# A change to a kernel

A Trainium2 kernel in raw Bass. Each change is traced through the code before it is run; then its result is given, and at the end why.

## The inputs

From the reference program:

~~~python
kernel_name = 'mk_gnn_preln_d4_gnn_r32_9aa2c1'
~~~

The reference program's inputs, by name, type and shape:

~~~text
x: float32 [3125, 256]
src: int32 [50000]
dst: int32 [50000]
edge_attr_5: float32 [50000, 5]
edge_weight: float32 [50000]
L0_gnn_edge_rep: float32 [6250, 256]
L0_gnn_W1: float32 [512, 256]
L0_gnn_g1: float32 [256]
L0_gnn_b1: float32 [256]
L0_gnn_W2a: float32 [256, 512]
L0_gnn_g2a: float32 [512]
L0_gnn_b2a: float32 [512]
L0_gnn_W2b: float32 [512, 256]
L0_gnn_g2b: float32 [256]
L0_gnn_b2b: float32 [256]
L0_gnn_epsilon: float32 []
L1_gnn_lin0_w: float32 [256, 256]
L1_gnn_lin0_b: float32 [256]
L1_gnn_conv_w: float32 [3, 256, 256]
L2_gnn_weight: float32 [256, 256]
L2_gnn_attn_l: float32 [4, 64]
L2_gnn_attn_r: float32 [4, 64]
L3_gnn_W1: float32 [256, 256]
L3_gnn_b1: float32 [256]
L3_gnn_W2: float32 [256, 256]
L3_gnn_b2: float32 [256]
L3_gnn_wa1: float32 [256]
L3_gnn_ba1: float32 [1]
L3_gnn_wa2: float32 [256]
L3_gnn_ba2: float32 [1]
~~~

## The kernel

This version passes the check below. Parts that the changes do not touch are left out, as marked.

~~~python
from contextlib import ExitStack
import concourse.bass as bass
from concourse import mybir
ALU = mybir.AluOpType
ACT = mybir.ActivationFunctionType
F32 = mybir.dt.float32
I32 = mybir.dt.int32
AX_X = mybir.AxisListType.X
P = 128
N = 3125
E = 50000
H = 256
NT = -(-N // P)
NP = NT * P
LAST = N - (NT - 1) * P
BLK = 448
NB = -(-N // BLK)
LD = NB * BLK
JH = H // P
HALF = 7
CH = 392
ITER = CH // (2 * HALF)
NHALF = 2 * ITER
PER = -(-E // P)
LASTE = E - (P - 1) * PER
TC = CH + HALF
FIELDS = 7
BN_EPS = 1e-5
SPARE = NP * LD
MROWS = NP + P
COPIES = 3
HEADS = 4
OC = H // HEADS
XW = H + 2 * HEADS
GROUPS = ((0, 4), (4, 3))
RING = 3
RINGW = 4 * BLK
ALPHA = 0.9
VECS = (("g2a", 4), ("b2a", 4), ("g2b", 2), ("b2b", 2), ("lin0_b", 2), ("ab1", 2), ("wa1", 2))
V0 = {name: sum(n for _, n in VECS[:k]) for k, (name, _) in enumerate(VECS)}
LOADS = 6 + len(VECS) + 3
WP2 = 4
WTAIL = (CH - NHALF * WP2) // (2 * HALF)
assert WTAIL * 2 * HALF + NHALF * WP2 == CH
LAG = 3
NPAIR = -(-NT // 2)
LG = 5
def chain_per(c):
    return len([j for j in range(2 * HALF) if j % COPIES == c])
def chain_before(i, j):
    return chain_per(j % COPIES) * i + j // COPIES
def chain_total(c):
    return chain_per(c) * ITER
class Signal:
    def __init__(self, sem):
        self.sem, self.n, self.extra = sem, 0, 0
    def on(self, ins, by=1):
        ins.then_inc(self.sem, by)
        self.n += by
        return self.n + self.extra
def wait(eng, sem, value):
    if isinstance(value, int) and value <= 0:
        return
    eng.wait_ge(sem, value)
def loop(eng, count, body, signals=()):
    start = {s: s.n for s in signals}
    body(0)
    per = {s: s.n - start[s] for s in signals}
    with eng.Fori(1, count) as i:
        for s in signals:
            s.extra = per[s] * (i - 1)
        body(i)
    for s in signals:
        assert s.n == start[s] + 2 * per[s]
        s.extra = 0
        s.n = start[s] + per[s] * count
# ... lines 77 to 81 left out
    def add(stage, keys, who):
        plan.extend((stage, k, who) for k in keys)
# ... lines 84 to 108 left out
def gnn_kernel(nc, x, src, dst, edge_weight, edge_rep, W1, g1, b1, W2a, g2a, b2a, W2b, g2b, b2b,
# ... lines 110 to 117 left out
    with ExitStack() as ctx:
        def sb(name, shape, dt=F32):
            return ctx.enter_context(nc.sbuf_tensor(name, shape, dt))
        def sem(name):
            return ctx.enter_context(nc.semaphore(name))
        ctx.enter_context(nc.allow_non_contiguous_dma(reason="channel vectors onto partitions"))
        counts = nc.dram_tensor("counts", (SPARE + P, 1), F32).ap()
        weights = nc.dram_tensor("weights", (SPARE + P, 1), F32).ap()
        tab_p = nc.dram_tensor("tab_p", (NP, H), F32).ap()
        tab_q = nc.dram_tensor("tab_q", (NP, H), F32).ap()
        zbuf = nc.dram_tensor("zbuf", (P, CH, H), F32).ap()
        msum = [nc.dram_tensor(f"msum{c}", (MROWS, H), F32).ap() for c in range(COPIES)]
        tab_x = nc.dram_tensor("tab_x", (NP, XW), F32).ap()
        tab_l = nc.dram_tensor("tab_l", (NP, HEADS), F32).ap()
        counts_rows = counts[0:SPARE].rearrange("(r c) o -> r (c o)", c=LD)
        weights_rows = weights[0:SPARE].rearrange("(r c) o -> r (c o)", c=LD)
        W_ = NT * H
        reg = sb("reg", [P, 6 * W_])
        def view(at, *dims):
            n = 1
            for d in dims:
                n *= d
            v = reg[:, at:at + n]
            if len(dims) == 1:
                return v
            if len(dims) == 2:
                return v.rearrange("p (a b) -> p a b", a=dims[0])
            return v.rearrange("p (a b c) -> p a b c", a=dims[0], b=dims[1])
        RA, RB, RC, RD, RE, RF = (k * W_ for k in range(6))
        x_nat = view(RA, NT, H)
        g_nat = view(RB, NT, H)
        gT = view(RC, JH, NP)
        ring_t = sb("ring", [P, RING * RINGW])
        ring = [ring_t[:, k * RINGW:(k + 1) * RINGW] for k in range(RING)]
        at = RD
        gp = view(at, 2 * HALF, H); at += 2 * HALF * H
        gq = view(at, 2 * HALF, H); at += 2 * HALF * H
        zz = view(at, 2 * HALF, 2 * H); at += 4 * HALF * H
        table = view(at, TC, FIELDS); at += TC * FIELDS
        midx = view(at, TC).bitcast(I32); at += TC
        g1row = view(at, H); at += H
        b1row = view(at, H); at += H
        arow = view(at, H); at += H
        brow = view(at, H); at += H
        assert at <= 6 * W_
        zin = view(RD, 2 * HALF, H)
        mo = view(RD + 2 * HALF * H, 2 * HALF, H)
        p_nat, er_nat, erT = view(RD, NT, H), view(RE, NT, H), view(RF, JH, NP)
        mean_row = view(RE + TC, H)
        tmp_i = view(RE, TC).bitcast(I32)
        zeros = ring_t[:, 0:LD]
        raw_src = ring_t[:, LD:LD + PER].bitcast(I32)
        raw_dst = ring_t[:, LD + PER:LD + 2 * PER].bitcast(I32)
        raw_w = ring_t[:, LD + 2 * PER:LD + 3 * PER]
        at = LD + 3 * PER
        eqd = [ring_t[:, at + k * P:at + (k + 1) * P] for k in range(2)]; at += 2 * P
        eqp = [ring_t[:, at + k * P:at + (k + 1) * P] for k in range(2)]; at += 2 * P
        low = [ring_t[:, at + k * P:at + (k + 1) * P] for k in range(2)]; at += 2 * P
        junk = ring_t[:, at:at + P]; at += P
        assert at <= RING * RINGW
        uT, h2T, h3T = view(RD, JH, NP), view(RE, 2 * JH, NP), view(RD, JH, NP)
        xs, supT, x0T, dinv_row = view(RC, NT, H), view(RD, JH, NP), view(RE, JH, NP), view(RF, LD)
        xt_nat, xt_edge = view(RD, NT, XW), view(RD + NT * XW, NT, XW)
        mix = view(RD, NT, H)
        xiT, xj_nat, a1row = view(RD, JH, NP), view(RE, NT, H), view(RF, LD)
        att = [view(RD + k * RINGW, RINGW) for k in range(2)]
        xj_tmp, oT = view(RD, NT, H), view(RC, JH, NP)
        w1 = sb("w1", [P, 2 * JH, H])
        w2a = sb("w2a", [P, JH, 2 * H])
        w2b = sb("w2b", [P, 2 * JH, H])
        lin0 = sb("lin0", [P, JH, H])
        conv = sb("conv", [P, 3 * JH, H])
        gatw = sb("gatw", [P, JH, XW])
        w31 = sb("w31", [P, JH, H])
# ... lines 192 to 197 left out
        wcell = conv_flat[:, TC:2 * TC].bitcast(I32)
        ident = sb("ident", [P, P])
        ones = sb("ones", [P, P])
        cols = sb("cols", [P, P])
# ... lines 202 to 211 left out
        cell_f = sb("cell_f", [P, 2, HALF, 2])
        cell_ix = sb("cell_ix", [P, 2 * HALF], I32)
        w_vals = sb("w_vals", [P, 2 * HALF])
        w_ix = sb("w_ix", [P, 2 * HALF], I32)
        mslot = sb("mslot", [P, 2, HALF])
        m_ix = sb("m_ix", [P, 2 * HALF], I32)
        stats = sb("stats", [P, 28, 6])
        mv = sb("mv", [P, NT, 2])
        sc = sb("sc", [P, 4, NT])
        dinv = sb("dinv", [P, NT])
        a2 = sb("a2", [P, NT])
        epsc = sb("epsc", [P, 4])
        i_src = sb("i_src", [P, NT], I32)
        i_dst = sb("i_dst", [P, NT], I32)
        el = sb("el", [P, NT, HEADS])
        al = sb("al", [P, NT, HEADS])
        am = sb("am", [P, 2, NT])
        ps = [ctx.enter_context(nc.psum_tensor(f"ps{k}", [P, 512], F32)) for k in range(8)]
        memset_done = sem("memset_done")
        consts_ready = sem("consts_ready")
        raw_ready = sem("raw_ready")
        x_loaded = sem("x_loaded")
        er_loaded = sem("er_loaded")
        w_loaded = sem("w_loaded")
        w1_loaded = sem("w1_loaded")
        zeroed_c, zeroed_w, conv_loaded = sem("zeroed_c"), sem("zeroed_w"), sem("conv_loaded")
        pool_slots = sem("pool_slots")
        filled, drained_v, drained_a = sem("filled"), sem("drained_v"), sem("drained_a")
        drained = {"V": drained_v, "A": drained_a}
        ln_var, ln_std, ln_scale, ln_out = sem("ln_var"), sem("ln_std"), sem("ln_scale"), sem("ln_out")
        centred, tables_stored = sem("centred"), sem("tables_stored")
        prep_done, rows_ready, eq_ready, cnt_done, cell_ready = (
            sem("prep_done"), sem("rows_ready"), sem("eq_ready"), sem("cnt_done"), sem("cell_ready"))
        z_ready, sq_ready, stat_done = sem("z_ready"), sem("sq_ready"), sem("stat_done")
        gathered = [sem(f"gathered{k}") for k in range(2 * HALF)]
        count_added, weight_added = sem("count_added"), sem("weight_added")
        z_stored = [sem(f"z_stored{h}") for h in range(2)]
# ... lines 249 to 251 left out
        z_loaded = [sem(f"z_loaded{h}") for h in range(2)]
        affine, relu_done, m_rows, m_eq, m_sum, m_out, m_prep = (
            sem("affine"), sem("relu_done"), sem("m_rows"), sem("m_eq"), sem("m_sum"), sem("m_out"), sem("m_prep"))
        m_added = [sem(f"m_added{c}") for c in range(COPIES)]
        en_loaded, en_ready = sem("en_loaded"), sem("en_ready")
# ... lines 257 to 267 left out
        def nat(d, rows=NP):
            return d[0:(NT - 1) * P].rearrange("(t p) c -> p t c", p=P)
        def bcast(v, n):
            return v.unsqueeze(2).to_broadcast([v.shape[0], v.shape[1], n])
        def empty_bank(eng, g, also=()):
            eng.wait_ge(filled, g + 1)
            return ps[g % 8]
        def tiles_of(key, per):
            return range(key[-1] * per, min(NT, key[-1] * per + per))
        dense_last = {}
        passes = ["agg0", "agg10", "agg11", "agg12", "agg3"]
# ... lines 279 to 281 left out
        def tile_seq(pi, gi, t):
            return (pi * 2 + gi) * NT + t
        def uses_before(q):
            return q + 1 - (q + 1) // NT
        FIRST3 = tile_seq(4, 0, 0)
        def wait_tile_used(eng, q):
            if q >= FIRST3:
                eng.wait_ge(att_ready, q - FIRST3 + 1)
            elif q % NT == NT - 1:
                eng.wait_ge(filled, dense_last[q // NT // 2, q // NT % 2] + 1)
            else:
                eng.wait_ge(ring_used, uses_before(q))
        block = ctx.enter_context(nc.Block())
        @block.sync
        def _(sp):
# ... lines 297 to 307 left out
            def zero_matrix(m, done):
                rows = m[0:SPARE].rearrange("(t p c) o -> p t (c o)", p=P, c=LD)
                for t in range(NT):
                    sp.dma_start(rows[:, t, :], zeros[:, :]).then_inc(done, 16)
                sp.dma_start(m[SPARE:SPARE + P], zeros[:, 0:1]).then_inc(done, 16)
# ... lines 313 to 320 left out
            sp.wait_ge(row_free, 1)
            sp.dma_start(g1row, g1.unsqueeze(0).to_broadcast([P, H])).then_inc(late_rows, 16)
            sp.dma_start(b1row, b1.unsqueeze(0).to_broadcast([P, H])).then_inc(late_rows, 16)
            sp.dma_start(w2a[:, :, :], W2a.rearrange("(j p) n -> p j n", p=P)).then_inc(w_loaded, 16)
            sp.dma_start(w2b[:, :, :], W2b.rearrange("(j p) n -> p j n", p=P)).then_inc(w_loaded, 16)
# ... lines 326 to 329 left out
            for (name, n), v in zip(VECS, (g2a, b2a, g2b, b2b, lin0_b, ab1, wa1)):
                o = V0[name]
                sp.dma_start(vec[:, o:o + n], v.rearrange("(j p) -> p j", p=P)).then_inc(w_loaded, 16)
            sp.dma_start(epsc[:, 0:1], epsilon.unsqueeze(0).to_broadcast([P, 1])).then_inc(w_loaded, 16)
            sp.dma_start(epsc[:, 1:2], ba1.unsqueeze(0).to_broadcast([P, 1])).then_inc(w_loaded, 16)
            sp.dma_start(epsc[:, 2:3], ba2.unsqueeze(0).to_broadcast([P, 1])).then_inc(w_loaded, 16)
            for m in msum:
                rows = m.rearrange("(p a) c -> p (a c)", p=P)
# ... lines 338 to 341 left out
            def store_z(i):
                for h in range(2):
                    n = 2 * i + h
                    wait(sp, z_ready, HALF * (n + 1))
                    sp.dma_start(zbuf[:, bass.ds(HALF * n, HALF), :],
                                 zz[:, h * HALF:(h + 1) * HALF, 0:H]).then_inc(z_stored[h], 16)
# ... lines 348 to 352 left out
            def load_z(i):
                for h in range(2):
                    n = 2 * i + h
                    wait(sp, m_sum, HALF * (n - 1) if isinstance(n, int) else HALF * (n - 1))
                    sp.dma_start(zin[:, h * HALF:(h + 1) * HALF, :],
                                 zbuf[:, bass.ds(HALF * n, HALF), :]).then_inc(z_loaded[h], 16)
            loop(sp, ITER, load_z)
            for c in range(COPIES):
                sp.wait_ge(m_added[c], 16 * chain_total(c))
            sp.wait_ge(m_eq, CH)
            sp.wait_ge(m_out, CH)
            for c, r in enumerate((RB, RE, RF)):
                sp.dma_start(view(r, NT, H), msum[c][0:NP].rearrange("(t p) c -> p t c", p=P)).then_inc(en_loaded, 16)
            def stream(pi):
                rows = counts_rows if pi in (0, 4) else weights_rows
                for gi, (b0, nb) in enumerate(GROUPS):
                    for t in range(NT):
                        q = tile_seq(pi, gi, t)
                        if q == 0:
                            sp.wait_ge(count_added, 16 * CH)
                            sp.wait_ge(m_sum, CH)
                        if pi == 1 and gi == 0 and t == 0:
                            sp.wait_ge(weight_added, 16 * CH)
# ... lines 376 to 380 left out
            for pi in range(4):
                stream(pi)
                if pi == 0:
                    sp.wait_ge(filled, number["Q", (12,)] + 1)
                    sp.dma_start(attn[:, 0, :], attn_l.rearrange("h d -> (h d)").unsqueeze(0).to_broadcast([P, H])).then_inc(gat_loaded, 16)
                    sp.dma_start(attn[:, 1, :], attn_r.rearrange("h d -> (h d)").unsqueeze(0).to_broadcast([P, H])).then_inc(gat_loaded, 16)
            sp.wait_ge(drained_a, nth[number["xt", (NT - 1,)]])
            sp.dma_start(tab_x.rearrange("(t p) c -> p t c", p=P), xt_nat).then_inc(xt_stored, 16)
            sp.dma_start(tab_l.rearrange("(t p) c -> p t c", p=P), xt_nat[:, :, H:H + HEADS]).then_inc(xt_stored, 16)
            sp.wait_ge(filled, number["h3", (JH - 1, NB - 1)] + 1)
            sp.dma_start(ab2row, ab2.unsqueeze(0).to_broadcast([P, H])).then_inc(gat_loaded, 16)
            sp.dma_start(wa2row, wa2.unsqueeze(0).to_broadcast([P, H])).then_inc(gat_loaded, 16)
            stream(4)
            sp.wait_ge(out_ready, 1)
# ... lines 395 to 399 left out
        def _(pool):
            pool.memset(ident[:, :], 0.0).then_inc(consts_ready, 1)
            pool.memset(ones[:, :], 1.0).then_inc(consts_ready, 1)
            pool.wait_ge(consts_ready, 2)
            pool.affine_select(out=ident[:, :], in_=ident[:, :], compare_op=ALU.not_equal, fill=1.0,
                               base=0, pattern=[[-1, P]], channel_multiplier=1).then_inc(consts_ready, 1)
            pool.iota(cols[:, :], [[1, P]], base=0, channel_multiplier=0, allow_small_or_imprecise_dtypes=True).then_inc(consts_ready, 1)
            pool.affine_select(out=prior[:, :], in_=ones[:, :], compare_op=ALU.is_gt, fill=0.0,
                               base=0, pattern=[[-1, P]], channel_multiplier=1).then_inc(consts_ready, 1)
            pool.memset(rank[:, 0:1], 0.0).then_inc(consts_ready, 1)
            pool.iota(rank[:, 1:2], [[0, 1]], base=SPARE, channel_multiplier=1, allow_small_or_imprecise_dtypes=True).then_inc(consts_ready, 1)
            pool.iota(rank[:, 2:3], [[0, 1]], base=NP, channel_multiplier=1, allow_small_or_imprecise_dtypes=True).then_inc(consts_ready, 1)
            pool.wait_ge(tables_stored, 16 * 8)
            pool.wait_ge(zeroed_c, 16 * (NT + 1))
# ... lines 414 to 436 left out
            def weight_slots(o, w, n):
                pool.tensor_copy(w_vals[:, o:o + n], wval[:, bass.ds(w, n)])
                pool.wait_ge(slots.sem, slots.on(pool.tensor_copy(w_ix[:, o:o + n], wcell[:, bass.ds(w, n)])))
            def add_weights(o, w):
                wait(pool, weight_added, 16 * w)
                pool.sem_inc(pool_go, 1)
                pool.indirect_dma_start(
                    weights, bass.IndirectOffsetOnAxis(ap=w_ix[:, o:o + 1], axis=0),
                    w_vals[:, o:o + 1], None, compute_op=ALU.add,
                ).then_inc(weight_added, 16)
            pool.wait_ge(zeroed_w, 16 * (NT + 1 + 4 * COPIES))
            pool.wait_ge(cell_ready, NHALF + 1)
            def messages(i):
                for h in range(2):
# ... lines 451 to 458 left out
                    for k in range(HALF):
                        j = h * HALF + k
                        wait(pool, m_out, 2 * HALF * i + j + 1)
                        wait(pool, m_added[j % COPIES], 16 * chain_before(i, j))
                        pool.sem_inc(pool_go, 1)
# ... lines 464 to 470 left out
            def tail(i):
                for h in range(2):
                    w = NHALF * WP2 + HALF * (2 * i + h)
                    pool.wait_ge(weight_added, 16 * (w - HALF))
                    pool.sem_inc(pool_go, 1)
                    weight_slots(h * HALF, w, HALF)
                    for k in range(HALF):
                        add_weights(h * HALF + k, w + k)
# ... lines 479 to 494 left out
        def _(act):
            act_step = Signal(ctx.enter_context(nc.semaphore("act_step")))
            def emptied(ins):
                ins.then_inc(drained_a, 1)
            def layernorm(k):
                def apply(q):
                    act.wait_ge(ln_scale, k * (NT // LG) + q + 1)
                    for t in range(q * LG, (q + 1) * LG):
                        act.activation(g_nat[:, t, :], x_nat[:, t, :], ACT.Relu, bias=sc[:, 3, t:t + 1],
                                       scale=sc[:, 2, t:t + 1]).then_inc(ln_out, 1)
# ... lines 505 to 511 left out
            def copy_pairs(stage, dest):
                for g in range(-(-NT // 2)):
                    q = number[stage, (g,)]
                    bank = empty_bank(act, q)
                    ts = tiles_of((g,), 2)
                    emptied(act.activation(dest[:, ts[0]:ts[-1] + 1, :],
                                           bank[:, 0:len(ts) * H].rearrange("p (t c) -> p t c", c=H), ACT.Copy))
            layernorm(0)
            copy_pairs("P", p_nat)
            act.wait_ge(drained_v, nth[number["hT", (JH - 1, 6)]])
            copy_pairs("Q", g_nat)
            def squares(i):
                for h in range(2):
                    n = 2 * i + h
                    wait(act, stat_done, HALF * (n - 1))
                    for k in range(HALF):
                        j = h * HALF + k
                        wait(act, z_ready, 2 * HALF * i + j + 1)
                        act.activation(zz[:, j, H:2 * H], zz[:, j, 0:H], ACT.Square).then_inc(sq_ready, 1)
            loop(act, ITER, squares)
            act.wait_ge(bn_var, 1)
            act.activation(arow, arow, ACT.Sqrt).then_inc(bn_std, 1)
            act.wait_ge(deg_var, 1)
            act.activation(sc[:, 1, :], sc[:, 0, :], ACT.Sqrt).then_inc(deg_std, 1)
            def relu_half(n, h):
                wait(act, affine, n + 1)
                act.activation(zin[:, h * HALF:(h + 1) * HALF, :], zin[:, h * HALF:(h + 1) * HALF, :],
                               ACT.Relu).then_inc(relu_done, 1)
            def sums(i):
                for h in range(2):
                    n = 2 * i + h
                    for k in range(HALF):
                        j = h * HALF + k
                        c = 2 * HALF * i + j
                        wait(act, m_sum, c + 1)
                        wait(act, m_added[j % COPIES], 16 * (chain_before(i, j) + 1 - chain_per(j % COPIES)))
                        act.activation(mo[:, j, :], ps[5 + j % 2][:, 0:H], ACT.Copy).then_inc(m_out, 1)
                    if h == 0:
                        relu_half(n + 1, 1)
                    else:
                        relu_half(n + 1, 0)
            relu_half(0, 0)
            loop(act, ITER - 1, sums)
            i = ITER - 1
            for h in range(2):
                for k in range(HALF):
                    j = h * HALF + k
                    c = 2 * HALF * i + j
                    act.wait_ge(m_sum, c + 1)
                    act.wait_ge(m_added[j % COPIES], 16 * (chain_before(i, j) + 1 - chain_per(j % COPIES)))
                    act.activation(mo[:, j, :], ps[5 + j % 2][:, 0:H], ACT.Copy).then_inc(m_out, 1)
                if h == 0:
                    relu_half(NHALF - 1, 1)
            act.wait_ge(en_ready, 1)
            for stage, dest, nj in (("h2", h2T, 2 * JH), ("h3", h3T, JH)):
                if stage == "h3":
                    act.wait_ge(filled, number["h2", (2 * JH - 1, NB - 1)] + 1)
                for j in range(nj):
                    for b in range(NB):
                        bank = empty_bank(act, number[stage, (j, b)])
                        emptied(act.activation(dest[:, j, b * BLK:(b + 1) * BLK], bank[:, 0:BLK], ACT.Copy))
                r = 0 if stage == "h2" else 1
                act.wait_ge(bnn_var, r + 1)
                act.activation(sc[:, 1, 0:nj], sc[:, 0, 0:nj], ACT.Sqrt).then_inc(bnn_std, 1)
                act.wait_ge(bnn_scale, r + 1)
                for j in range(nj):
                    act.activation(dest[:, j, 0:LD], dest[:, j, 0:LD], ACT.Relu, bias=sc[:, 3, j:j + 1],
                                   scale=sc[:, 2, j:j + 1]).then_inc(bnn_relu, 1)
            layernorm(1)
# ... lines 581 to 589 left out
            for t in range(NT):
                bank = empty_bank(act, number["xt", (t,)])
                emptied(act.activation(xt_nat[:, t, :], bank[:, 0:XW], ACT.Copy))
            act.wait_ge(exp_in, 1)
            act.activation(al[:, :, :], al[:, :, :], ACT.Exp).then_inc(exp_out, 1)
# ... lines 595 to 607 left out
            for b0, nb in GROUPS:
                for t in range(NT):
                    if u >= 2 and (u - 2) % NT == NT - 1:
                        act.wait_ge(filled, dense_last[4, (u - 2) // NT] + 1)
                    elif u >= 2:
                        act.wait_ge(att_used, uses_before(u - 2))
                    act.activation(att[u % 2][:, 0:nb * BLK], a1row[:, b0 * BLK:(b0 + nb) * BLK], ACT.Sigmoid,
# ... lines 615 to 617 left out
        def _(pe):
            def open_bank(g):
                if g >= 8:
                    who = plan[g - 8][2]
                    pe.wait_ge(drained[who], nth[g - 8])
                return ps[g % 8]
            def to_T(stage, src_nat, done, base):
                for j in range(JH):
                    for gi in range(-(-NT // 4)):
                        bank = open_bank(number[stage, (j, gi)])
                        ts = tiles_of((gi,), 4)
                        for t in ts:
                            if done is not None:
                                pe.wait_ge(done, base + t + 1)
                            m = pe.transpose(bank[:, (t - ts[0]) * P:(t - ts[0] + 1) * P],
                                             src_nat[:, t, j * P:(j + 1) * P], ident[:, :])
                        m.then_inc(filled, 1)
            def node_rows(stage, lhs, rhs, width=H, per=2, nk=JH, base=0, block_ready=None):
                for gi in range(-(-NT // per)):
                    bank = open_bank(number[stage, (gi,)])
                    ts = tiles_of((gi,), per)
                    if block_ready:
                        wait_block(block_ready, min(NB - 1, ((ts[-1] + 1) * P - 1) // BLK))
                    for t in ts:
                        for k in range(nk):
                            m = pe.matmul(bank[:, (t - ts[0]) * width:(t - ts[0] + 1) * width],
                                          lhs[:, k, t * P:(t + 1) * P], rhs[:, base + k, :],
                                          start=(k == 0), stop=(k == nk - 1))
                    m.then_inc(filled, 1)
            def wait_block(name, b):
                for b0, nb in GROUPS:
                    if b0 <= b < b0 + nb:
                        pe.wait_ge(drained_v, nth[number[name, (b0, JH - 1, b)]])
            def node_cols(stage, w, rhs, nj, nk, ready=None, block_ready=None):
                for j in range(nj):
                    for b in range(NB):
                        bank = open_bank(number[stage, (j, b)])
                        if block_ready and j == 0:
                            wait_block(block_ready, b)
                        for k in range(nk):
                            if ready is not None and j == 0 and b == 0:
                                pe.wait_ge(*ready(k))
                            m = pe.matmul(bank[:, 0:BLK], w[:, k, j * P:(j + 1) * P], rhs[:, k, b * BLK:(b + 1) * BLK],
                                          start=(k == 0), stop=(k == nk - 1))
                        m.then_inc(filled, 1)
            def back(stage, src_T):
                for gi in range(-(-NT // 2)):
                    bank = open_bank(number[stage, (gi,)])
                    ts = tiles_of((gi,), 2)
                    for t in ts:
                        for j in range(JH):
                            o = (t - ts[0]) * H + j * P
                            m = pe.transpose(bank[:, o:o + P], src_T[:, j, t * P:(t + 1) * P], ident[:, :])
                    m.then_inc(filled, 1)
            def dense(pi, lhs, ready=None):
                name = passes[pi]
                for gi, (b0, nb) in enumerate(GROUPS):
                    for t in range(NT):
# ... lines 676 to 679 left out
                        if pi == 4:
                            pe.wait_ge(att_ready, u + 1)
                            rows = att[u % 2]
                        else:
                            pe.wait_ge(ring_full[q % RING], 16 * (q // RING + 1))
                            rows = ring[q % RING]
                        for j in range(JH):
                            for b in range(b0, b0 + nb):
                                g = number[name, (b0, j, b)]
                                bank = open_bank(g) if t == 0 else ps[g % 8]
                                m = pe.matmul(bank[:, 0:BLK], lhs[:, t, j * P:(j + 1) * P],
                                              rows[:, (b - b0) * BLK:(b - b0 + 1) * BLK],
# ... lines 692 to 694 left out
                        if t < NT - 1:
                            m.then_inc(att_used if pi == 4 else ring_used, 1)
            pe.wait_ge(consts_ready, 8)
            to_T("hT", g_nat, ln_out, 0)
            pe.wait_ge(w1_loaded, 16)
            pe.wait_ge(drained_v, nth[number["hT", (JH - 1, 6)]])
            node_rows("P", gT, w1)
            pe.wait_ge(er_loaded, 48)
            to_T("erT", er_nat, None, 0)
            pe.wait_ge(drained_v, nth[number["erT", (JH - 1, 6)]])
            node_rows("Q", erT, w1, base=JH)
            for k, nat_t in enumerate((p_nat, g_nat)):
                bank = open_bank(number["mean", (k,)])
                pe.wait_ge(drained_a, nth[number["P" if k == 0 else "Q", (12,)]])
                for t in range(NT):
                    m = pe.matmul(bank[:, 0:H], ones[:, :], nat_t[:, t, :], start=(t == 0), stop=(t == NT - 1))
                m.then_inc(filled, 1)
            g = number["mean", (1,)]
            pe.wait_ge(drained_v, nth[g])
            pe.wait_ge(drained_a, nth[number["Q", (12,)]])
            rows_bank, cnt_bank, deg_bank, stat_bank = (ps[0], ps[1]), ps[2], ps[3], ps[4]
            pe.wait_ge(memset_done, 3)
            pe.matmul(deg_bank[:, 0:NT], junk[:, :], ones[:, 0:NT], start=True, stop=False, skip_group_check=True)
            pe.matmul(stat_bank[:, :], junk[:, :], x_nat[:, 0:2, :], start=True, stop=False, skip_group_check=True)
            def chunk_rows(n, h, k):
                c = HALF * n + k
                if k == 0:
                    wait(pe, prep_done, n + 1)
                wait(pe, eq_ready, c - 1)
                bank = rows_bank[(h * HALF + k) % 2]
                pe.matmul(bank[:, 0:P], slot[:, h, k, 0:1].to_broadcast([P, P]), ident[:, :], start=True, stop=True)
                pe.matmul(bank[:, P:2 * P], slot[:, h, k, 1:2].to_broadcast([P, P]), ident[:, :],
                          start=True, stop=True).then_inc(rows_ready, 1)
            def chunk_counts(n, h, k):
                c = HALF * n + k
                s = (h * HALF + k) % 2
                if k == 0:
                    wait(pe, cell_ready, n)
                wait(pe, eq_ready, c + 1)
                pe.matmul(cnt_bank[:, 2 * k:2 * k + 2], eqp[s], cw[:, h, k, :], start=True, stop=True,
                          skip_group_check=True)
                pe.matmul(deg_bank[:, 0:NT], low[s], high[:, s, :], start=False, stop=False,
                          skip_group_check=True).then_inc(cnt_done, 1)
            def chunk_stats(c, j):
                wait(pe, sq_ready, c + 1)
                pe.matmul(stat_bank[:, :], ones[:, :], zz[:, j, :], start=False, stop=False,
                          skip_group_check=True).then_inc(stat_done, 1)
            for k in range(HALF):
                chunk_rows(0, 0, k)
                chunk_counts(0, 0, k)
            def phase1(i):
                for h in range(2):
                    n = 2 * i + h
                    for k in range(HALF):
                        chunk_rows(n + 1, 1 - h, k)
                        chunk_counts(n + 1, 1 - h, k)
                        if k >= LAG:
                            chunk_stats(2 * HALF * i + h * HALF + k - LAG, h * HALF + k - LAG)
                    for k in range(HALF - LAG, HALF):
                        chunk_stats(2 * HALF * i + h * HALF + k, h * HALF + k)
            loop(pe, ITER, phase1)
            pe.wait_ge(bn_var, 1)
            pe.wait_ge(deg_var, 1)
            def phase2(i):
                for h in range(2):
                    n = 2 * i + h
                    for k in range(HALF):
                        j = h * HALF + k
                        c = 2 * HALF * i + j
                        if k == 0:
                            wait(pe, m_prep, n + 1)
                            for kk in range(2):
                                m_row(c + kk, j + kk, h, kk)
                        elif k + 1 < HALF:
                            m_row(c + 1, j + 1, h, k + 1)
                        if k == 0:
                            wait(pe, relu_done, n + 1)
                        wait(pe, m_eq, c + 1)
                        wait(pe, m_out, c - 1)
                        pe.matmul(ps[5 + j % 2][:, 0:H], eqd[j % 2], zin[:, j, :], start=True, stop=True).then_inc(m_sum, 1)
            def m_row(c, j, h, k):
                wait(pe, m_eq, c - 1)
                pe.matmul(ps[j % 2][:, 0:P], mslot[:, h, k:k + 1].to_broadcast([P, P]), ident[:, :],
                          start=True, stop=True).then_inc(m_rows, 1)
            loop(pe, ITER, phase2)
            pe.wait_ge(en_ready, 1)
            dense(0, g_nat)
            pe.wait_ge(w_loaded, 16 * LOADS)
            node_cols("h2", w2a, uT, 2 * JH, JH, block_ready="agg0")
            node_cols("h3", w2b, h2T, JH, 2 * JH, ready=lambda k: (bnn_relu, k + 1))
            pe.wait_ge(bnn_relu, 3 * JH)
            pe.wait_ge(tail0, 1)
            back("back0", h3T)
            to_T("gT1", g_nat, ln_out, NT)
            pe.wait_ge(drained_v, nth[number["gT1", (JH - 1, 6)]])
            node_cols("x0", lin0, gT, JH, JH)
            pe.wait_ge(drained_a, nth[number["x0", (JH - 1, NB - 1)]])
            pe.wait_ge(sup_tail, 1)
            back("x0n", x0T)
            for gi in range(-(-NT // 4)):
                bank = open_bank(number["dinv", (gi,)])
                ts = tiles_of((gi,), 4)
                for t in ts:
                    m = pe.matmul(bank[:, (t - ts[0]) * P:(t - ts[0] + 1) * P],
                                  dinv[:, t:t + 1].to_broadcast([P, P]), ident[:, :], start=True, stop=True)
                m.then_inc(filled, 1)
            for li in range(3):
# ... lines 802 to 813 left out
            for b in range(NB):
                bank = open_bank(number["a1", (b,)])
                for k in range(JH):
                    m = pe.matmul(bank[:, 0:BLK], vec[:, V0["wa1"] + k:V0["wa1"] + k + 1].to_broadcast([P, P]),
                                  xiT[:, k, b * BLK:(b + 1) * BLK], start=(k == 0), stop=(k == JH - 1))
                m.then_inc(filled, 1)
# ... lines 820 to 825 left out
        def _(v):
            step = Signal(ctx.enter_context(nc.semaphore("dve_step")))
            loop_signals = [step]
            def do(ins):
                v.wait_ge(step.sem, step.on(ins))
            def emptied(ins):
                ins.then_inc(drained_v, 1)
            def after(g):
                v.wait_ge(drained_v, nth[g])
            def layernorm(k, ready=lambda q: None):
                def scales(q):
                    ts = slice(q * LG, (q + 1) * LG)
                    v.wait_ge(ln_std, k * (NT // LG) + q + 1)
                    do(v.reciprocal(sc[:, 2, ts], sc[:, 1, ts]))
                    v.scalar_tensor_tensor(sc[:, 3, ts], mv[:, ts, 0], -1.0, sc[:, 2, ts], ALU.mult, ALU.mult).then_inc(ln_scale, 1)
# ... lines 841 to 853 left out
            def copy_T(stage, dest):
                for j in range(JH):
                    for gi in range(-(-NT // 4)):
                        bank = empty_bank(v, number[stage, (j, gi)])
                        ts = tiles_of((gi,), 4)
                        emptied(v.tensor_copy(dest[:, j, ts[0] * P:(ts[-1] + 1) * P], bank[:, 0:len(ts) * P]))
            def pair_bank(stage, gi):
                bank = empty_bank(v, number[stage, (gi,)])
                ts = tiles_of((gi,), 2)
                return slice(ts[0], ts[-1] + 1), bank[:, 0:len(ts) * H].rearrange("p (t c) -> p t c", c=H)
            def add_pairs(stage):
                for gi in range(-(-NT // 2)):
                    ts, got = pair_bank(stage, gi)
                    emptied(v.tensor_tensor(x_nat[:, ts, :], x_nat[:, ts, :], got, ALU.add))
                after(number[stage, (12,)])
# ... lines 869 to 876 left out
            for k, nat_t in enumerate((p_nat, g_nat)):
                bank = empty_bank(v, number["mean", (k,)])
                v.tensor_scalar(mean_row, bank[:, 0:H], 1.0 / N, None, ALU.mult).then_inc(drained_v, 1)
                after(number["mean", (k,)])
                v.tensor_tensor(nat_t, nat_t, mean_row.unsqueeze(1).to_broadcast([P, NT, H]), ALU.subtract).then_inc(centred, 1)
                v.wait_ge(centred, k + 1)
            v.wait_ge(raw_ready, 96)
# ... lines 884 to 893 left out
            do(v.tensor_copy(table[:, :, 4], tmp_i))
            do(v.scalar_tensor_tensor(table[:, :, 3], table[:, :, 4], -float(P), table[:, :, 1], ALU.mult, ALU.add))
            v.wait_ge(consts_ready, 8)
            for f, hi, lo in ((5, 1, 0), (6, 0, 1)):
                do(v.scalar_tensor_tensor(table[:, :, f], table[:, :, hi], float(LD), table[:, :, lo], ALU.mult, ALU.add))
                do(v.tensor_scalar(table[:, :, f], table[:, :, f], rank[:, 1:2], None, ALU.subtract))
            do(v.memset(cw[:, :, :, 0:1], 1.0))
            v.memset(stats[:, 0, 0:1], 0.0).then_inc(row_free, 1)
            def prep(n, h):
                wait(v, cnt_done, HALF * (n - 1))
                cs = bass.ds(HALF * n, HALF)
                do(v.tensor_copy(slot[:, h], table[:, cs, :]))
                v.tensor_copy(cw[:, h, :, 1], slot[:, h, :, 2])
                v.tensor_copy(pair_ix[:, 2 * h * HALF:2 * (h + 1) * HALF].rearrange("p (k f) -> p k f", f=2),
                              slot[:, h, :, 0:2]).then_inc(prep_done, 1)
            def equal(n, h, k):
                c = HALF * n + k
                s = (h * HALF + k) % 2
                bank = ps[s]
                wait(v, rows_ready, c + 1)
                wait(v, cnt_done, c - 1)
                sd = step.on(v.tensor_scalar(eqd[s], bank[:, P:2 * P], slot[:, h, k, 1:2], None, ALU.is_equal))
                v.tensor_scalar(low[s], cols[:, :], slot[:, h, k, 3:4], slot[:, h, k, 2:3], ALU.is_equal, ALU.mult)
                v.tensor_scalar(high[:, s, :], cols[:, 0:NT], slot[:, h, k, 4:5], None, ALU.is_equal)
                v.wait_ge(step.sem, sd)
                v.scalar_tensor_tensor(eqp[s], bank[:, 0:P], slot[:, h, k, 0:1], eqd[s], ALU.is_equal,
                                       ALU.mult).then_inc(eq_ready, 1)
                do(v.tensor_tensor_reduce(junk, eqd[s], prior[:, :], 1.0, 0.0, ALU.mult, ALU.add, first_d[:, h, k:k + 1]))
                wait(v, eq_ready, c + 1)
                do(v.tensor_tensor_reduce(junk, eqp[s], prior[:, :], 1.0, 0.0, ALU.mult, ALU.add, first_p[:, h, k:k + 1]))
            def cells(n, h):
                cs = bass.ds(HALF * n, HALF)
                wait(v, cnt_done, HALF * (n + 1))
                wait(v, count_added, 16 * HALF * (n - 1))
                got = ps[2][:, 0:2 * HALF].rearrange("p (k f) -> p k f", f=2)
                v.tensor_copy(vals[:, h * HALF:(h + 1) * HALF], got[:, :, 0])
                v.tensor_copy(wval[:, cs], got[:, :, 1])
                v.tensor_scalar(first_p[:, h, :], first_p[:, h, :], 0.0, None, ALU.is_equal)
                v.tensor_scalar(mslot[:, h, :], slot[:, h, :, 1], rank[:, 2:3], None, ALU.subtract)
                do(v.tensor_scalar(first_d[:, h, :], first_d[:, h, :], 0.0, None, ALU.is_equal))
                v.tensor_tensor(mslot[:, h, :], mslot[:, h, :], first_d[:, h, :], ALU.mult)
                v.tensor_tensor(cell_f[:, h, :, 0], slot[:, h, :, 5], first_p[:, h, :], ALU.mult)
                do(v.tensor_tensor(cell_f[:, h, :, 1], slot[:, h, :, 6], first_p[:, h, :], ALU.mult))
                v.tensor_scalar(midx[:, cs], mslot[:, h, :], rank[:, 2:3], None, ALU.add)
                v.tensor_scalar(wcell[:, cs], cell_f[:, h, :, 1], rank[:, 1:2], None, ALU.add)
                v.tensor_scalar(cell_ix[:, h * HALF:(h + 1) * HALF], cell_f[:, h, :, 0],
                                rank[:, 1:2], None, ALU.add).then_inc(cell_ready, 1)
            def add_z(i, h, k):
                j = h * HALF + k
                n = 2 * i + h
                wait(v, gathered[j], 32 * (i + 1))
                if k == 0:
                    wait(v, z_stored[h], 16 * i)
                    wait(v, stat_done, HALF * (n - 1))
                v.tensor_tensor(zz[:, j, 0:H], gp[:, j, :], gq[:, j, :], ALU.add).then_inc(z_ready, 1)
# ... lines 949 to 952 left out
            def phase1(i):
                for h in range(2):
                    n = 2 * i + h
                    prep(n + 1, 1 - h)
                    for k in range(HALF):
                        equal(n + 1, 1 - h, k)
                        if k >= LAG:
                            add_z(i, h, k - LAG)
                    cells(n + 1, 1 - h)
                    for k in range(HALF - LAG, HALF):
                        add_z(i, h, k)
# ... lines 964 to 966 left out
            v.wait_ge(cell_ready, NHALF + 1)
            do(v.tensor_scalar(brow, ps[4][:, 0:H], 1.0 / E, None, ALU.mult))
            do(v.tensor_tensor(arow, brow, brow, ALU.mult))
            do(v.scalar_tensor_tensor(arow, ps[4][:, H:2 * H], 1.0 / E, arow, ALU.mult, ALU.subtract))
            do(v.tensor_scalar(arow, arow, 0.0, None, ALU.max))
            v.tensor_scalar(arow, arow, BN_EPS, None, ALU.add).then_inc(bn_var, 1)
            v.wait_ge(cnt_done, HALF * (NHALF + 1))
            do(v.tensor_scalar(dinv[:, :], ps[3][:, 0:NT], 0.0, None, ALU.is_gt))
            do(v.tensor_tensor(sc[:, 2, :], ps[3][:, 0:NT], dinv[:, :], ALU.mult))
            do(v.tensor_tensor(sc[:, 2, :], sc[:, 2, :], dinv[:, :], ALU.subtract))
            v.tensor_scalar(sc[:, 0, :], sc[:, 2, :], 1.0, None, ALU.add).then_inc(deg_var, 1)
            v.wait_ge(bn_std, 1)
            do(v.reciprocal(arow, arow))
            do(v.tensor_tensor(arow, arow, g1row, ALU.mult))
            do(v.tensor_tensor(brow, brow, arow, ALU.mult))
            do(v.tensor_tensor(brow, b1row, brow, ALU.subtract))
            v.wait_ge(deg_std, 1)
            do(v.reciprocal(sc[:, 2, :], sc[:, 1, :]))
            do(v.tensor_tensor(dinv[:, :], dinv[:, :], sc[:, 2, :], ALU.mult))
            def m_half(n, h, i_of):
                wait(v, m_sum, HALF * (n - 1))
                v.tensor_copy(mslot[:, h, :], table[:, bass.ds(HALF * n, HALF), 1]).then_inc(m_prep, 1)
                hs = slice(h * HALF, (h + 1) * HALF)
                wait(v, z_loaded[h], 16 * (i_of + 1))
                do(v.tensor_tensor(zin[:, hs, :], zin[:, hs, :], arow.unsqueeze(1).to_broadcast([P, HALF, H]), ALU.mult))
                v.tensor_tensor(zin[:, hs, :], zin[:, hs, :], brow.unsqueeze(1).to_broadcast([P, HALF, H]),
                                ALU.add).then_inc(affine, 1)
            def m_equal(i, h):
                for k in range(HALF):
                    j = h * HALF + k
                    c = 2 * HALF * i + j
                    wait(v, m_rows, c + 1)
                    wait(v, m_sum, c - 1)
                    v.tensor_scalar(eqd[j % 2], ps[j % 2][:, 0:P], mslot[:, h, k:k + 1], None, ALU.is_equal).then_inc(m_eq, 1)
            m_half(0, 0, 0)
            def phase2(i):
                m_equal(i, 0)
                m_half(2 * i + 1, 1, i)
                m_equal(i, 1)
                m_half(2 * i + 2, 0, i + 1)
            loop(v, ITER - 1, phase2, loop_signals)
            m_equal(ITER - 1, 0)
            m_half(NHALF - 1, 1, ITER - 1)
            m_equal(ITER - 1, 1)
            v.wait_ge(en_loaded, 48)
            do(v.tensor_tensor(g_nat, g_nat, view(RE, NT, H), ALU.add))
            v.tensor_tensor(g_nat, g_nat, view(RF, NT, H), ALU.add).then_inc(en_ready, 1)
            v.wait_ge(w_loaded, 16 * LOADS)
            do(v.tensor_scalar(epsc[:, 3:4], epsc[:, 0:1], 1.0, None, ALU.add))
            for b0, nb in GROUPS:
                for j in range(JH):
                    for b in range(b0, b0 + nb):
# ... lines 1019 to 1022 left out
            for r, (stage, src_T, nj, gam, bet) in enumerate((("h2", h2T, 2 * JH, "g2a", "b2a"), ("h3", h3T, JH, "g2b", "b2b"))):
                for j in range(nj):
                    for b in range(NB):
                        v.wait_ge(drained_a, nth[number[stage, (j, b)]])
                        last = v.bn_stats(stats[:, j * NB + b, :], src_T[:, j, b * BLK:min(N, (b + 1) * BLK)])
                do(last)
                for j in range(nj):
# ... lines 1030 to 1047 left out
            for gi in range(-(-NT // 4)):
                bank = empty_bank(v, number["dinv", (gi,)])
                o = gi * 4 * P
                n = min(4 * P, LD - o)
                emptied(v.tensor_scalar(dinv_row[:, o:o + n], bank[:, 0:n], 1.0 - ALPHA, None, ALU.mult))
            after(number["dinv", (6,)])
            def scale_pair(gi):
                ts = slice(2 * gi, min(NT, 2 * gi + 2))
                v.tensor_tensor(xs[:, ts, :], g_nat[:, ts, :], bcast(dinv[:, ts], H), ALU.mult).then_inc(xs_ready, 1)
            v.wait_ge(filled, number["x0", (JH - 1, NB - 1)] + 1)
# ... lines 1058 to 1127 left out
            def drain_out(gi):
                b0, nb = GROUPS[gi]
                for j in range(JH):
                    for b in range(b0, b0 + nb):
                        bank = empty_bank(v, number["agg3", (b0, j, b)])
                        emptied(v.tensor_copy(oT[:, j, b * BLK:(b + 1) * BLK], bank[:, 0:BLK]))
# ... lines 1134 to 1148 left out
_INS = ['x', 'src', 'dst', 'edge_weight', 'L0_gnn_edge_rep', 'L0_gnn_W1', 'L0_gnn_g1', 'L0_gnn_b1', 'L0_gnn_W2a',
# ... lines 1150 to 1152 left out
def kernel(**inputs):
# ... lines 1154 to 1159 left out
    for name in _INS:
# ... lines 1161 to 1164 left out
        args.append(nc.dram_tensor(f"in_{name}_dram", a.shape, _mybir.dt.from_np(a.dtype), kind="ExternalInput").ap())
    args.append(nc.dram_tensor("out_0_dram", (N, H), F32, kind="ExternalOutput").ap())
# ... lines 1167 to 1170 left out
~~~

## The check

Each version is built for the chip and then run in the instruction-level simulator with its race detector on. The run must end, and the outputs must be finite and agree with the reference within bounds. A version can fail by a data race, a semaphore race, a deadlock, NaN or inf, wrong values, a read of memory that it has not written, or a refusal by the build. The simulator fills memory that was never written with NaN and refuses most reads of bytes that still belong to an earlier tile. The race detector takes semaphore waits and drains, with what follows from them, as order. Queue order serves between TensorE's matmuls and transposes, except in the row-tile case below; on another engine it does not order a compute instruction's write after an earlier compute instruction's read, whatever the distance. It also counts as data races, when nothing orders them, two engines on one PSUM bank and 32-partition quadrant, reads included; two matmuls from different row tiles of one tiling mode into one bank and quadrant; and two Pool instructions in which different Q7 cores both read or both write the same 16 partitions, the cores being counted from each operand's start partition. A wait on an engine's compute instruction covers its earlier compute instructions. Most reads of SBUF or PSUM bytes last written under another tensor's name are refused, padding included.

## Change 1, to the kernel above

~~~diff
--- before.py
+++ after.py
@@ -170,6 +170,7 @@
         raw_dst = ring_t[:, LD + PER:LD + 2 * PER].bitcast(I32)
         raw_w = ring_t[:, LD + 2 * PER:LD + 3 * PER]
         at = LD + 3 * PER
+        eqm = [ring_t[:, at + k * P:at + (k + 1) * P] for k in range(HALF)]
         eqd = [ring_t[:, at + k * P:at + (k + 1) * P] for k in range(2)]; at += 2 * P
         eqp = [ring_t[:, at + k * P:at + (k + 1) * P] for k in range(2)]; at += 2 * P
         low = [ring_t[:, at + k * P:at + (k + 1) * P] for k in range(2)]; at += 2 * P
@@ -227,6 +228,9 @@
         al = sb("al", [P, NT, HEADS])
         am = sb("am", [P, 2, NT])
         ps = [ctx.enter_context(nc.psum_tensor(f"ps{k}", [P, 512], F32)) for k in range(8)]
+        def row_slot(k):
+            return ps[(0, 1, 5, 6)[k // 2]][:, (k % 2) * 2 * P:(k % 2 + 1) * 2 * P]
+        sum_bank = (ps[2], ps[7])
         memset_done = sem("memset_done")
         consts_ready = sem("consts_ready")
         raw_ready = sem("raw_ready")
@@ -545,7 +549,7 @@
                         c = 2 * HALF * i + j
                         wait(act, m_sum, c + 1)
                         wait(act, m_added[j % COPIES], 16 * (chain_before(i, j) + 1 - chain_per(j % COPIES)))
-                        act.activation(mo[:, j, :], ps[5 + j % 2][:, 0:H], ACT.Copy).then_inc(m_out, 1)
+                        act.activation(mo[:, j, :], sum_bank[j % 2][:, 0:H], ACT.Copy).then_inc(m_out, 1)
                     if h == 0:
                         relu_half(n + 1, 1)
                     else:
@@ -559,7 +563,7 @@
                     c = 2 * HALF * i + j
                     act.wait_ge(m_sum, c + 1)
                     act.wait_ge(m_added[j % COPIES], 16 * (chain_before(i, j) + 1 - chain_per(j % COPIES)))
-                    act.activation(mo[:, j, :], ps[5 + j % 2][:, 0:H], ACT.Copy).then_inc(m_out, 1)
+                    act.activation(mo[:, j, :], sum_bank[j % 2][:, 0:H], ACT.Copy).then_inc(m_out, 1)
                 if h == 0:
                     relu_half(NHALF - 1, 1)
             act.wait_ge(en_ready, 1)
@@ -712,7 +716,7 @@
             g = number["mean", (1,)]
             pe.wait_ge(drained_v, nth[g])
             pe.wait_ge(drained_a, nth[number["Q", (12,)]])
-            rows_bank, cnt_bank, deg_bank, stat_bank = (ps[0], ps[1]), ps[2], ps[3], ps[4]
+            cnt_bank, deg_bank, stat_bank = ps[2], ps[3], ps[4]
             pe.wait_ge(memset_done, 3)
             pe.matmul(deg_bank[:, 0:NT], junk[:, :], ones[:, 0:NT], start=True, stop=False, skip_group_check=True)
             pe.matmul(stat_bank[:, :], junk[:, :], x_nat[:, 0:2, :], start=True, stop=False, skip_group_check=True)
@@ -720,8 +724,8 @@
                 c = HALF * n + k
                 if k == 0:
                     wait(pe, prep_done, n + 1)
-                wait(pe, eq_ready, c - 1)
-                bank = rows_bank[(h * HALF + k) % 2]
+                wait(pe, eq_ready, c - HALF + 1)
+                bank = row_slot(k)
                 pe.matmul(bank[:, 0:P], slot[:, h, k, 0:1].to_broadcast([P, P]), ident[:, :], start=True, stop=True)
                 pe.matmul(bank[:, P:2 * P], slot[:, h, k, 1:2].to_broadcast([P, P]), ident[:, :],
                           start=True, stop=True).then_inc(rows_ready, 1)
@@ -739,14 +743,17 @@
                 wait(pe, sq_ready, c + 1)
                 pe.matmul(stat_bank[:, :], ones[:, :], zz[:, j, :], start=False, stop=False,
                           skip_group_check=True).then_inc(stat_done, 1)
+            def rows_ahead(n, h, k):
+                for kk in range(3) if k == 0 else range(k + 2, min(k + 3, HALF)):
+                    chunk_rows(n, h, kk)
             for k in range(HALF):
-                chunk_rows(0, 0, k)
+                rows_ahead(0, 0, k)
                 chunk_counts(0, 0, k)
             def phase1(i):
                 for h in range(2):
                     n = 2 * i + h
                     for k in range(HALF):
-                        chunk_rows(n + 1, 1 - h, k)
+                        rows_ahead(n + 1, 1 - h, k)
                         chunk_counts(n + 1, 1 - h, k)
                         if k >= LAG:
                             chunk_stats(2 * HALF * i + h * HALF + k - LAG, h * HALF + k - LAG)
@@ -763,18 +770,15 @@
                         c = 2 * HALF * i + j
                         if k == 0:
                             wait(pe, m_prep, n + 1)
-                            for kk in range(2):
-                                m_row(c + kk, j + kk, h, kk)
-                        elif k + 1 < HALF:
-                            m_row(c + 1, j + 1, h, k + 1)
-                        if k == 0:
+                            for kk in range(HALF):
+                                m_row(c + kk, h, kk)
                             wait(pe, relu_done, n + 1)
                         wait(pe, m_eq, c + 1)
                         wait(pe, m_out, c - 1)
-                        pe.matmul(ps[5 + j % 2][:, 0:H], eqd[j % 2], zin[:, j, :], start=True, stop=True).then_inc(m_sum, 1)
-            def m_row(c, j, h, k):
-                wait(pe, m_eq, c - 1)
-                pe.matmul(ps[j % 2][:, 0:P], mslot[:, h, k:k + 1].to_broadcast([P, P]), ident[:, :],
+                        pe.matmul(sum_bank[j % 2][:, 0:H], eqm[k], zin[:, j, :], start=True, stop=True).then_inc(m_sum, 1)
+            def m_row(c, h, k):
+                wait(pe, m_eq, c - HALF + 1)
+                pe.matmul(row_slot(k)[:, 0:P], mslot[:, h, k:k + 1].to_broadcast([P, P]), ident[:, :],
                           start=True, stop=True).then_inc(m_rows, 1)
             loop(pe, ITER, phase2)
             pe.wait_ge(en_ready, 1)
@@ -909,7 +913,7 @@
             def equal(n, h, k):
                 c = HALF * n + k
                 s = (h * HALF + k) % 2
-                bank = ps[s]
+                bank = row_slot(k)
                 wait(v, rows_ready, c + 1)
                 wait(v, cnt_done, c - 1)
                 sd = step.on(v.tensor_scalar(eqd[s], bank[:, P:2 * P], slot[:, h, k, 1:2], None, ALU.is_equal))
@@ -996,8 +1000,8 @@
                     j = h * HALF + k
                     c = 2 * HALF * i + j
                     wait(v, m_rows, c + 1)
-                    wait(v, m_sum, c - 1)
-                    v.tensor_scalar(eqd[j % 2], ps[j % 2][:, 0:P], mslot[:, h, k:k + 1], None, ALU.is_equal).then_inc(m_eq, 1)
+                    wait(v, m_sum, c - HALF + 1)
+                    v.tensor_scalar(eqm[k], row_slot(k)[:, 0:P], mslot[:, h, k:k + 1], None, ALU.is_equal).then_inc(m_eq, 1)
             m_half(0, 0, 0)
             def phase2(i):
                 m_equal(i, 0)
~~~

### Trace

1. The hunks, in the diff's order.
   - `eqm`: seven [P, P] views of `ring_t`, starting where `eqd` starts.
   - `row_slot(k)`: half banks of ps0, ps1, ps5 and ps6. `sum_bank`: ps2 and ps7.
   - ScalarE `sums` and its last trip: read `sum_bank[j % 2]` instead of ps5/ps6.
   - PE: `rows_bank` goes; `chunk_rows` waits `eq_ready` at c - HALF + 1 and writes `row_slot(k)`.
   - PE: `rows_ahead` issues row chunks up to two ahead, in the prologue and in `phase1`.
   - PE `phase2`: all seven `m_row` calls at k == 0; the sum matmul reads `eqm[k]` and writes `sum_bank`; `m_row` waits `m_eq` at c - HALF + 1.
   - VectorE `equal`: reads `row_slot(k)`.
   - VectorE `m_equal`: waits `m_sum` at c - HALF + 1, writes `eqm[k]`, reads `row_slot(k)`.

2. Space and ownership of `eqm`. The views after `at` are `eqd` (2P), `eqp` (2P), `low` (2P) and `junk` (P), 7P together. `eqm` has HALF = 7 views of P, so it covers exactly those bytes and nothing past them, and `assert at <= RING * RINGW` still bounds it. The tensor name remains `ring`. Each `eqm[k]` is written by `m_equal` before the sum matmul reads it, because PE waits `m_eq >= c + 1`.

3. Can the first `eqm` writes hit bytes that phase 1 matmuls still read? PE reads `eqp[s]` in the count matmul and `low[s]` in the degree matmul, whose `cnt_done` increment covers both. VectorE has `v.wait_ge(cnt_done, HALF * (NHALF + 1))` before `dinv`, hence before any `m_equal`. That line closes the cross-engine reuse. VectorE's own reads of `eqd` and `eqp` in the two reduces sit inside `do(...)`, which waits for each one.

4. Coverage of `rows_ahead`. At k = 0 it issues 0, 1, 2; at k = 1 it issues 3; k = 2 gives 4; k = 3 gives 5; k = 4 gives 6; k = 5 is range(7, 7) and k = 6 is range(8, 7), both empty. Seven rows, each once and ascending, so `rows_ready` reaches c + 1 with chunk c. `chunk_counts` at k = 0 needs `eq_ready >= c + 1`, which VectorE raises after row 0. The counts add up, and no cycle appears there.

5. Slot reuse in `chunk_rows`. For n = 1, k = 0, c = 7 the wait is `eq_ready >= 1`, raised by chunk 0's last reader of the slot, the `eqp` instruction. In a middle half n = 28, k = 3, c = 199 the wait is 193, meaning chunk 192, which used the same slot. The same bytes are therefore protected. This says nothing of the other half of the bank.

6. Bank map of `row_slot`: k = 0 and 1 are ps0 columns 0-255 and 256-511; k = 2 and 3 share ps1; k = 4 and 5 share ps5; k = 6 is in ps6. Each bank is 512 fp32, 2 KiB, so two slots fill one bank. Formerly consecutive chunks alternated between whole banks ps0 and ps1.

7. Does anything keep PE's write of slot 1 away from VectorE's read of slot 0? Prologue, n = 0, h = 0, k = 0 on PE:
   - `chunk_rows(0, 0, 0)`: waits `prep_done >= 1`; `wait(pe, eq_ready, -6)` returns at once; two matmuls into ps0[0:256], the second raising `rows_ready` to 1.
   - `chunk_rows(0, 0, 1)`: no `prep_done` wait; `wait(pe, eq_ready, -5)` returns at once; two matmuls into ps0[256:512], then `rows_ready` 2.
   - `chunk_rows(0, 0, 2)`: the `eq_ready` bound is -4; writes ps1.
   - Only then does `chunk_counts` wait `eq_ready >= 1`.

   VectorE in `equal(0, 0, 0)`: `wait(v, rows_ready, c + 1)` is a wait for 1, then `tensor_scalar(eqd[0], bank[:, P:2 * P], ...)` reads ps0[128:256], and the `eqp` instruction reads ps0[0:128]. (The call for n = 0 is in left-out lines; the printed body fixes its waits.) With `rows_ready` at 1, the matmuls of chunk 1 may still be writing ps0.

   VectorE does not wait for 2, and PE does not wait for `eq_ready` 1. The matmuls and the read are on two engines, in one bank and all four quadrants, with no order in either direction. The Trainium skill's PSUM page states that the conflict goes by bank and 32-partition quadrant, not by address, and covers a TensorE write beside a VectorE read even at disjoint columns.

8. The same thing in the printed loop. At i = 0, h = 0, `rows_ahead(1, 1, 0)` writes chunk 7 (bound 1) and chunk 8 (bound 2), both bounds already met by the prologue's counts. `equal(1, 1, 0)` waits `rows_ready >= 8` and reads ps0, while chunk 8's matmuls write ps0. In a middle trip n + 1 = 28, chunks 196 and 197 have bounds 190 and 191, also met; VectorE's wait is 197, short of 198. The last half n + 1 = 56 gives chunks 392 and 393 with the same pattern. Later pairs also share: at k = 1 PE writes chunk k = 3 into ps1 while VectorE may read k = 2 there, after `rows_ready` covers k = 2.

9. Phase 2 with the same slots. For c = 0, PE issues seven `m_row` matmuls with bounds -6 to 0, all passing. `m_equal` waits `m_rows >= 1` and reads ps0[0:128] while `m_row(1, 0, 1)` writes ps0[256:384]. The next half, c = 7, repeats it with bounds 1 to 7. A second place with the same defect.

10. `sum_bank`. ps2 was `cnt_bank`; its last reader is `cells` on VectorE, whose `cell_ready` precedes `bn_var` on that queue under `v.wait_ge(cell_ready, NHALF + 1)`, and PE waits `bn_var`. ps7 and ps2 are then alternated by PE and ScalarE under `m_sum >= c + 1` and `m_out >= c - 1`, so the bank's previous copy is done. This one is clean. The earlier tenants of ps5 and ps6 come from the plan, partly left out; PE waits for the drains of the mean and Q stages first.

11. Phase 2 progress: `m_row` c + 6 needs `m_eq >= c`, supplied by the previous half, and `m_equal` at c needs `m_sum >= c - 6`, also the previous half. No cycle. `eqm[k]` is rewritten only after matmul c - 7 has read it.

12. Weighing: buffers, counts and progress hold. The shared row banks do not: the unordered pair of step 7 exists on every schedule and arises in the first half, ahead of all later places. A matmul write and a VectorE read in ps0 should be reported as a PSUM bank conflict.

Verdict before the run: it fails with a data race (chance of passing: 3 in 100).

### Result

The version failed with a data race.

~~~text
PsumBankConflict: PSUM bank conflict (core 0): DVE READ(ps0) and the earlier PE WRITE(ps0) both use PSUM bank 0, partitions 0-31, and nothing orders them: the earlier instruction is PE instruction #256 and engine DVE is only synchronized with PE instructions through #254.
Prior Instruction I-3307 :  PE Matmult out=[dt.float32@ps0_set+384:[[512, 128], [1, 128]]] in=[dt.float32@ident_set:[[128, 128], [1, 128]], dt.float32@slot_set+8:[[98, 128], [0, 128]]] start_tensor_calc=True stop_tensor_calc=True tile_size=(128, 128) tile_position=(0, 0)  update:S[rows_ready]++1
Current Instruction I-7435 : DVE TensorScalarPtr wait:S[rows_ready]>=1 out=[dt.float32@ring_set+4309:[[5376, 128], [1, 128]]] in=[dt.float32@ps0_set+128:[[512, 128], [1, 128]], dt.float32@slot_set+1:[[98, 128], [1, 1]]] op0=AluOpType.is_equal reverse0=False op1=AluOpType.bypass reverse1=False apply_transpose=False is_tensor_scalar_addr=False is_scalar_tensor_tensor=False is_tensor_tensor_scan=False negate_second_output=False  update:S[dve_step]++1
~~~

## Trying a fix

Step 7 found this fault: PE instruction #256 is the write at ps0+384, the second matmul of row chunk 1, while the DVE read at ps0+128 waits only for `rows_ready` >= 1, synchronized through #254. Steps 8 and 9 give its repeats. VectorE has to wait until both slots of its bank are written, in `equal` and `m_equal`.

~~~diff
--- before.py
+++ after.py
@@ -915,5 +915,5 @@
                 s = (h * HALF + k) % 2
                 bank = row_slot(k)
-                wait(v, rows_ready, c + 1)
+                wait(v, rows_ready, c + 1 + min(1 - k % 2, HALF - 1 - k))
                 wait(v, cnt_done, c - 1)
                 sd = step.on(v.tensor_scalar(eqd[s], bank[:, P:2 * P], slot[:, h, k, 1:2], None, ALU.is_equal))
@@ -1000,5 +1000,5 @@
                     j = h * HALF + k
                     c = 2 * HALF * i + j
-                    wait(v, m_rows, c + 1)
+                    wait(v, m_rows, c + 1 + min(1 - k % 2, HALF - 1 - k))
                     wait(v, m_sum, c - HALF + 1)
                     v.tensor_scalar(eqm[k], row_slot(k)[:, 0:P], mslot[:, h, k:k + 1], None, ALU.is_equal).then_inc(m_eq, 1)
~~~

At k = 0, 2 and 4 VectorE now waits for the partner row as well; k = 6 stands alone. The next half's rows follow PE waits for every earlier `eq_ready` or `m_eq`, so the reverse direction is ordered too. The new risk is a deadlock, but PE issues row k + 1 at step k - 1, or at step 0, needing only earlier equalities. Phase 2 issues all seven first. A fault in left-out lines remains possible. Chance of passing: 90 in 100.

The patched version passed the check.

The pass confirms the added waits in `equal` and `m_equal` together; neither was run alone, and the patched version was not run on a chip. The patch cures the fault with real order. It gives up only VectorE's start on chunks k = 0, 2 and 4 before the partner row is written. The forecast's "needing only earlier equalities" is too narrow: PE also waits for `prep_done`, `cell_ready` and earlier halves' `sq_ready`.

## Why change 1 failed

The deciding rule is the check's, and the Trainium skill's PSUM page gives it too: two engines may not use one bank and quadrant unordered, even at different columns. Before the change, consecutive chunks used whole banks ps0 and ps1. A read after `wait(v, rows_ready, c + 1)` had its bank to itself, and `wait(pe, eq_ready, c - 1)` kept chunk c out of it until chunk c - 2 had been read.

A chip would be exposed too: the page reports `PSUM_COLLISION` and wrong data for a TensorE write overlapping a VectorE read in one bank and quadrant. This kernel on a chip: not run.

The trace in hindsight. Step 7 decided it, naming the kind of access pair that the message reports, and its reading of the left-out call of `equal` for n = 0 was confirmed by the run. Steps 8 and 9 named the same defect in the loop and in `phase2`. The failing run stopped before them; the patched version changes both waits and passes. Step 10 leaned on the partly left-out plan for ps5 and ps6; the patched version keeps those banks and `sum_bank`, which settles that doubt for the check.

To carry over. When slots that had a PSUM bank each are packed two to a bank, check that every access to that bank, reads included, is ordered, before or after, against every access by another engine in the same 32-partition quadrants, whatever the columns.
